# A change to a kernel

A Trainium2 kernel in raw Bass. Each change is traced through the code before it is run; then its result is given, and at the end why.

## The inputs

From the reference program:

~~~python
kernel_name = 'mk_audio_tower_d1_tok_audfeat256_r4_9af0e5'
~~~

The reference program's inputs, by name, type and shape:

~~~text
x: float32 [128, 125, 64]
L0_tok_w: float32 [5, 1, 64]
L0_tok_b: float32 [64]
L0_tok_gamma: float32 [64]
L0_tok_beta: float32 [64]
L0_tok_alpha: float32 [64]
L0_attn_A_log: float32 [16]
L0_attn_D_param: float32 [64]
L0_attn_scale: float32 [64]
L0_attn_W_dt: float32 [64, 64]
L0_attn_b_dt: float32 [64]
L0_attn_W_B: float32 [16, 64]
L0_attn_b_B: float32 [16]
L0_attn_W_C: float32 [16, 64]
L0_attn_b_C: float32 [16]
L0_ffn_Wr: float32 [64, 64]
L0_ffn_br: float32 [64]
L0_ffn_W1: float32 [64, 64, 128]
L0_ffn_b1: float32 [64, 128]
L0_ffn_W2: float32 [64, 128, 64]
L0_ffn_b2: float32 [64, 64]
~~~

## The kernel

This version passes the check below.

~~~python
from contextlib import ExitStack
import concourse.bass as bass
from concourse import mybir
F32 = mybir.dt.float32
I32 = mybir.dt.int32
U32 = mybir.dt.uint32
ALU = mybir.AluOpType
ACT = mybir.ActivationFunctionType
ET = mybir.EngineType
AX_X = mybir.AxisListType.X
P = 128
T_IN = 125
C = 64
TAPS = 5
L = 63
GL = 7
NG = L // GL
CHUNKS = 3
GPC = NG // CHUNKS
CL = GL * GPC
N = 16
S = L + 1
DC = 16
NDC = C // DC
U = DC * S
BANK = 512
E = 64
HID = 128
TOK = P * L
ROW = 68
TILES = L + E - 1
PAIRS = TILES // 2
UNIT = 3
EPS_GN = 0.001
EPS_LN = 1e-05
DT_MIN = 1e-19
DT_RESTART = 1e18
NPROJ = C + 2 * N
DVE_HC = (5, 13)
NV = len(DVE_HC)
NPL = N - NV
H_CR, HCV_CR, HCP_CR, ADD_CR, G_CR, H2_CR = 4, 1, 1, 2, 1, 1
RING = 4
WRING = 7
YRING = 4
WROW = HID + 2 * C + 1
def dve_upto(k):
    return sum(j in DVE_HC for j in range(k + 1)) - sum(j + N in DVE_HC for j in range(k + 1, 0))
def pool_upto(k):
    return k + 1 - dve_upto(k)
class Chain:
    def __init__(self, eng, sem, at=0):
        self.eng, self.sem, self.at = eng, sem, at
    def link(self, ins):
        ins.then_inc(self.sem, 1)
        self.at = self.at + 1
        self.eng.wait_ge(self.sem, self.at)
def build(nc, x, w, b, gamma, beta, alpha, A_log, D_param, scale, W_dt, b_dt, W_B, b_B, W_C, b_C,
          Wr, br, W1, b1, W2, b2, out):
    sorted_rows = [nc.dram_tensor(f"sorted_rows{k}", (TILES * P, C), F32, kind="Internal").ap() for k in range(2)]
    expert_out = [nc.dram_tensor(f"expert_out{k}", (TILES * P, C), F32, kind="Internal").ap() for k in range(2)]
    packed = nc.dram_tensor("packed", (E, P, WROW), F32, kind="Internal").ap()
    with ExitStack() as ctx:
        def sb(name, shape, dt=F32):
            return ctx.enter_context(nc.sbuf_tensor(name, shape, dt))
        def sem(name):
            return ctx.enter_context(nc.semaphore(name))
        XPAIRS = L + 2
        x_w1 = sb("x_w1", [P, XPAIRS * P])
        hg = sb("hg", [P, L, C])
        xp1 = sb("xp1", [P, L, ROW])
        dt_t = sb("dt_t", [P, C * S])
        xt = sb("xt", [P, XPAIRS * P])
        us_lg = sb("us_lg", [P, C * S])
        bc = sb("bc", [P, 2 * N, S])
        w_ring = sb("w_ring", [P, 4, U])
        hh_ring = sb("hh_ring", [P, 5, U])
        ident = sb("ident", [P, P])
        ident2 = sb("ident2", [P, C])
        ones = sb("ones", [P, P])
        tri = sb("tri", [P, P])
        wconv = sb("wconv", [P, 3, C])
        wcol = sb("wcol", [P, 3])
        wst = sb("wst", [NPROJ, C + 1])
        wcat = sb("wcat", [C + 1, NPROJ])
        wr = sb("wr", [C + 1, E])
        vecs = sb("vecs", [P, 6, C])
        a_log = sb("a_log", [P, N])
        a_exp = sb("a_exp", [P, 4, N])
        eps = sb("eps", [P, 3])
        stats = sb("stats", [P, NG, 6])
        gn = sb("gn", [P, 4])
        ln_s = sb("ln_s", [P, 4, CL])
        pad_rows = sb("pad_rows", [P, 2 * UNIT * C])
        mx = sb("mx", [P, L, 8])
        mi = sb("mi", [P, L, 8], U32)
        top = sb("top", [P, 7, L])
        iota_e = sb("iota_e", [P, E])
        iota_e_i = sb("iota_e_i", [P, E], I32)
        seg = sb("seg", [P, 3, CHUNKS, E])
        small = sb("small", [P, 7, E])
        small_i = sb("small_i", [P, E], I32)
        lstat = sb("lstat", [P, L, 6])
        lsm = sb("lsm", [P, 7, L])
        gate2 = sb("gate2", [P, L])
        slot_i = sb("slot_i", [P, 2, L], I32)
        tile_no_i = sb("tile_no_i", [P, 1], I32)
        tile_no = sb("tile_no", [P, 1])
        tile_e = sb("tile_e", [P, 2])
        te = sb("te", [1, 2 * P], I32)
        uT = xt[0:C + 1, 0:3 * GL * P].rearrange("p (k n) -> p k n", k=3)
        dt = dt_t[:, :]
        tmp = xt[:, 0:C * S]
        up = xt[:, C * S:2 * C * S]
        us3 = us_lg[:, :].rearrange("p (d s) -> p d s", s=S)
        logits = us_lg[:, 0:L * E].rearrange("p (l e) -> p l e", e=E)
        hh_flat = hh_ring[:, :, :].rearrange("p k n -> p (k n)")
        gtmp = hh_flat[:, 0:CL * C].rearrange("p (l d) -> p l d", d=C)
        mask = [v.rearrange("p (c e l) -> p c e l", c=CHUNKS, l=CL)
                for v in (hh_flat[:, 0:E * L], xt[:, C * S:C * S + E * L])]
        w_flat = w_ring[:, :, :].rearrange("p k n -> p (k n)")
        cen = w_flat[:, 0:2 * CL * C].rearrange("p (k l d) -> p k l d", k=2, d=C)
        sq = w_flat[:, 2 * CL * C:3 * CL * C].rearrange("p (l d) -> p l d", d=C)
        rank = [v.rearrange("p (c e l) -> p c e l", c=CHUNKS, l=CL) for v in (w_flat[:, 0:E * L], xt[:, 0:E * L])]
        o = WRING * 2 * WROW
        w_in = x_w1[:, 0:o].rearrange("p (k t n) -> p k t n", k=WRING, n=WROW)
        rows_in = x_w1[:, o:o + RING * UNIT * P].rearrange("p (k q n) -> p k q n", k=RING, n=P)
        o += RING * UNIT * P
        xT_e = x_w1[:, o:o + 2 * P].rearrange("p (k n) -> p k n", k=2)
        o += 2 * P
        hT_e = x_w1[:, o:o + 4 * P].rearrange("p (k t n) -> p k t n", k=2, n=P)
        o += 4 * P
        y_e = x_w1[:, o:o + YRING * 2 * C].rearrange("p (k t d) -> p k t d", k=YRING, d=C)
        y1 = xt[:, 0:L * C].rearrange("p (l d) -> p l d", d=C)
        y2 = xt[:, L * C:2 * L * C].rearrange("p (l d) -> p l d", d=C)
        ps = ctx.enter_context(nc.psum_tensor("ps", [P, 8, BANK], F32))
        def banks(a, n):
            return ps[:, a:a + n, :].rearrange("p k n -> p (k n)")
        s_x = [sem(f"s_x{g}") for g in range(NG)]
        s_settled = sem("s_settled")
        s_xready = sem("s_xready")
        s_vecs = sem("s_vecs")
        s_wcol = sem("s_wcol")
        s_wproj = sem("s_wproj")
        s_moew = sem("s_moew")
        s_pack = sem("s_pack")
        s_padw = sem("s_padw")
        s_zero = sem("s_zero")
        s_pool = sem("s_pool")
        s_ident = sem("s_ident")
        s_consts = sem("s_consts")
        s_wconv = sem("s_wconv")
        s_xT = sem("s_xT")
        s_xTc = sem("s_xTc")
        s_conv = sem("s_conv")
        s_y = sem("s_y")
        s_wT = sem("s_wT")
        s_wcat = sem("s_wcat")
        s_dve = sem("s_dve")
        s_act = sem("s_act")
        s_gnvar = sem("s_gnvar")
        s_gnsd = sem("s_gnsd")
        s_cen = sem("s_cen")
        s_sq = sem("s_sq")
        s_var = sem("s_var")
        s_sd = sem("s_sd")
        s_ln = sem("s_ln")
        s_uT = sem("s_uT")
        s_uTc = sem("s_uTc")
        s_proj = sem("s_proj")
        s_projc = sem("s_projc")
        s_us = sem("s_us")
        s_aexp = sem("s_aexp")
        s_acols = sem("s_acols")
        s_bdiv = sem("s_bdiv")
        s_lnp = sem("s_lnp")
        s_dt = sem("s_dt")
        s_r0 = sem("s_r0")
        s_up = sem("s_up")
        s_w = sem("s_w")
        s_th = sem("s_th")
        s_dA = sem("s_dA")
        s_g = sem("s_g")
        s_b = sem("s_b")
        s_h = sem("s_h")
        s_hcv = sem("s_hcv")
        s_hcp = sem("s_hcp")
        s_skip = sem("s_skip")
        s_add = sem("s_add")
        s_h2 = sem("s_h2")
        s_lg = sem("s_lg")
        s_lgc = sem("s_lgc")
        s_ediff = sem("s_ediff")
        s_eexp = sem("s_eexp")
        s_gate = sem("s_gate")
        s_stat = sem("s_stat")
        s_std = sem("s_std")
        s_nmr = sem("s_nmr")
        s_ln2 = sem("s_ln2")
        s_cnt = sem("s_cnt")
        s_tot = sem("s_tot")
        s_te = sem("s_te")
        s_off = sem("s_off")
        s_teT = sem("s_teT")
        s_tei = sem("s_tei")
        s_slot = sem("s_slot")
        s_disp = [sem(f"s_disp{k}") for k in range(2)]
        s_rows = [sem(f"s_rows{k}") for k in range(RING)]
        s_win = [sem(f"s_win{k}") for k in range(WRING)]
        s_rT = sem("s_rT")
        s_rTc = sem("s_rTc")
        s_hid = sem("s_hid")
        s_reluA = sem("s_reluA")
        s_reluB = sem("s_reluB")
        s_yps = sem("s_yps")
        s_yb = sem("s_yb")
        s_st = [sem(f"s_st{k}") for k in range(YRING)]
        s_yl = [[sem(f"s_yl{k}_{g}") for g in range(NG)] for k in range(2)]
        s_fin = sem("s_fin")
        s_out = sem("s_out")
        def h_buf(k):
            return hh_ring[:, k % 2, :].rearrange("p (d s) -> p d s", s=S)
        def hc_buf(k):
            return hh_ring[:, 2 + k % 2, :].rearrange("p (d s) -> p d s", s=S)
        def settle(eng):
            eng.sem_inc(s_settled, 1)
        def experts(engine, g):
            return nc.values_load_multi_w_load_instructions(te[0:1, bass.ds(g, 4)], engines=[engine],
                                                            min_val=0, max_val=E - 1, skip_runtime_bounds_check_because=
                                                            "te is a count of experts, clamped to E - 1")[1]
        block = ctx.enter_context(nc.Block())
        @block.sync
        def _(sp):
            flat = x.rearrange("b t c -> b (t c)")
            cut = [0] + [min((2 * GL * (g + 1) + 2), T_IN) for g in range(NG - 1)] + [T_IN]
            sp.dma_start(wcol[0:C, 0:1], w[4, 0, :].rearrange("(c a) -> c a", a=1)).then_inc(s_wcol, 16)
            for g in range(NG):
                a, z = cut[g] * C, cut[g + 1] * C
                sp.dma_start(x_w1[:, P + a:P + z], flat[:, a:z]).then_inc(s_x[g], 16)
            sp.dma_start(wst[0:C, 0:C], W_dt).then_inc(s_wproj, 16)
            sp.dma_start(wst[C:C + N, 0:C], W_B).then_inc(s_wproj, 16)
            sp.dma_start(wst[C + N:NPROJ, 0:C], W_C).then_inc(s_wproj, 16)
            sp.dma_start(wst[0:C, C:C + 1], b_dt.rearrange("(c a) -> c a", a=1)).then_inc(s_wproj, 16)
            sp.dma_start(wst[C:C + N, C:C + 1], b_B.rearrange("(c a) -> c a", a=1)).then_inc(s_wproj, 16)
            sp.dma_start(wst[C + N:NPROJ, C:C + 1], b_C.rearrange("(c a) -> c a", a=1)).then_inc(s_wproj, 16)
            for g in range(NG):
                sp.wait_ge(s_x[g], 16)
                sp.sem_inc(s_xready, 1)
            sp.wait_ge(s_pool, 5)
            for k in range(2):
                sp.dma_start(sorted_rows[k].rearrange("(p j t) r -> p j (t r)", p=P, t=2 * UNIT),
                             pad_rows[:, :].unsqueeze(1).broadcast_to([P, TILES // (2 * UNIT), 2 * UNIT * C])
                             ).then_inc(s_padw, 16)
            sp.dma_start(wr[0:C, :], Wr).then_inc(s_moew, 16)
            sp.dma_start(wr[C:C + 1, :], br.rearrange("(a e) -> a e", a=1)).then_inc(s_moew, 16)
            for s in range(2):
                sp.dma_start(packed[:, s * C:(s + 1) * C, 0:HID], W1).then_inc(s_pack, 16)
            sp.dma_start(packed[:, :, HID:HID + C], W2).then_inc(s_pack, 16)
            sp.dma_start(packed[:, :, HID + C:HID + 2 * C], b2.unsqueeze(1).broadcast_to([E, P, C])).then_inc(s_pack, 16)
            sp.dma_start(packed[:, :, HID + 2 * C:WROW], b1.unsqueeze(2), allow_slow_non_contiguous=True).then_inc(s_pack, 16)
            def load_weights(h, q, es):
                n = h * PAIRS + q
                if n >= WRING:
                    sp.wait_ge(s_yps, n - WRING + 1)
                    sp.wait_ge(s_yb, n - WRING + 1)
                for t in range(2):
                    sp.dma_start(w_in[:, n % WRING, t, :], packed[bass.ds(es[t], 1), :, :].rearrange("a p n -> (a p) n")
                                 ).then_inc(s_win[n % WRING], 16)
            def load_rows(h, u):
                n = h * (PAIRS // UNIT) + u
                if n >= RING:
                    sp.wait_ge(s_rT, UNIT * (n - RING + 1))
                sp.dma_start(rows_in[:, n % RING], sorted_rows[h][u * (2 * UNIT * P):(u + 1) * (2 * UNIT * P), :].rearrange(
                    "(t p) r -> p t r", t=2 * UNIT)).then_inc(s_rows[n % RING], 16)
            sp.wait_ge(s_pack, 16 * 5)
            sp.wait_ge(s_xT, NG)
            units = PAIRS // UNIT
            u = 0
            for n in range(2 * PAIRS):
                h, q = n // PAIRS, n % PAIRS
                while n >= WRING and u <= (n - WRING + 2) // UNIT + 1 and u < 2 * units:
                    if u % units == 0:
                        sp.wait_ge(s_disp[u // units], 16 * L)
                    load_rows(u // units, u % units)
                    u = u + 1
                if q == 0:
                    sp.wait_ge(s_tei, h + 1)
                if q % 2 == 0:
                    es = experts(ET.SP, h * P + 2 * q)
                load_weights(h, q, es[2 * (q % 2):2 * (q % 2) + 2])
            for g in range(NG):
                sp.wait_ge(s_fin, g + 1)
                sp.dma_start(out[:, g * GL:(g + 1) * GL, :], hg[:, g * GL:(g + 1) * GL, :]
                             ).then_inc(s_out, 16)
            sp.wait_ge(s_out, 16 * NG)
        @block.gpsimd
        def _(pool):
            ch = Chain(pool, s_pool)
            ch.link(pool.memset(ident[:, :], 0.0))
            ch.link(pool.memset(ident2[:, :], 0.0))
            pool.affine_select(out=ident[:, :], in_=ident[:, :], compare_op=ALU.not_equal, fill=1.0, base=0,
                               pattern=[[-1, P]], channel_multiplier=1).then_inc(s_ident, 1)
            for s in range(2):
                ch.link(pool.affine_select(out=ident2[:, :], in_=ident2[:, :], compare_op=ALU.not_equal,
                                           fill=1.0, base=-C * s, pattern=[[-1, C]], channel_multiplier=1))
            ch.link(pool.memset(pad_rows[:, :], 0.0))
            ch.link(pool.memset(ones[:, :], 1.0))
            ch.link(pool.memset(tri[:, :], 1.0))
            ch.link(pool.affine_select(out=tri[:, :], in_=tri[:, :], compare_op=ALU.is_gt, fill=0.0, base=0,
                                       pattern=[[1, P]], channel_multiplier=-1))
            pool.iota(iota_e_i[:, :], [[1, E]], base=0, channel_multiplier=0).then_inc(s_consts, 1)
            pool.iota(tile_no_i[:, :], [[P, 1]], base=0, channel_multiplier=1).then_inc(s_consts, 1)
            pool.memset(us3[:, :, 0:1], 0.0).then_inc(s_consts, 1)
            scale_b = vecs[:, 5, :].unsqueeze(2).broadcast_to([P, C, CL])
            pool.wait_ge(s_vecs, 16 * 6)
            for c in range(CHUNKS):
                pool.wait_ge(s_ln, c + 1)
                pool.tensor_tensor(us3[:, :, 1 + c * CL:1 + (c + 1) * CL],
                                   xp1[:, c * CL:(c + 1) * CL, 0:C].rearrange("p l d -> p d l"),
                                   scale_b, ALU.mult).then_inc(s_us, 1)
            up3 = up.rearrange("p (d s) -> p d s", s=S)
            def make_w(c, k):
                if k == 0:
                    pool.wait_ge(s_up, c + 1)
                pool.wait_ge(s_h, c * N + k + 1)
                settle(pool)
                pool.tensor_tensor(w_ring[:, k % 4, :].rearrange("p (d s) -> p d s", s=S),
                                   up3[:, bass.ds(c * DC, DC), :],
                                   bc[:, k:k + 1, :].broadcast_to([P, DC, S]), ALU.mult).then_inc(s_w, 1)
            def chunk(c, last):
                pool.wait_ge(s_add, c * (N + 1) + ADD_CR)
                settle(pool)
                pool.tensor_tensor(hh_ring[:, 4, :].rearrange("p (d s) -> p d s", s=S),
                                   us3[:, bass.ds(c * DC, DC), :],
                                   vecs[:, 4, bass.ds(c * DC, DC)].unsqueeze(2).broadcast_to([P, DC, S]),
                                   ALU.mult).then_inc(s_skip, 1)
                for k in range(N):
                    if k + 2 < N:
                        make_w(c, k + 2)
                    elif not last:
                        make_w(c + 1, k + 2 - N)
                    if k not in DVE_HC:
                        pool.wait_ge(s_h, c * N + k + 1 + H_CR)
                        pool.wait_ge(s_add, c * (N + 1) + k + ADD_CR)
                        pool.tensor_tensor(hc_buf(k), h_buf(k),
                                           bc[:, N + k:N + k + 1, :].broadcast_to([P, DC, S]),
                                           ALU.mult).then_inc(s_hcp, 1)
            pool.wait_ge(s_bdiv, 1)
            pool.wait_ge(s_us, CHUNKS)
            make_w(0, 0)
            make_w(0, 1)
            with pool.Fori(0, NDC - 1) as c:
                chunk(c, False)
            chunk(NDC - 1, True)
            pool.wait_ge(s_padw, 32)
            for k in range(2):
                for l in range(L):
                    if l % GL == 0:
                        if k == 0:
                            pool.wait_ge(s_ln2, l // GL + 1)
                        pool.wait_ge(s_slot, NG * k + l // GL + 1)
                    pool.indirect_dma_start(
                        out=sorted_rows[k], out_offset=bass.IndirectOffsetOnAxis(ap=slot_i[:, k, l:l + 1], axis=0),
                        in_=xp1[:, l, 0:C], in_offset=None).then_inc(s_disp[k], 16)
            for k, y in enumerate((y1, y2)):
                for j in range(YRING):
                    pool.wait_ge(s_st[j], 16 * (((k + 1) * PAIRS + YRING - 1 - j) // YRING))
                for l in range(L):
                    pool.indirect_dma_start(
                        out=y[:, l, :], out_offset=None, in_=expert_out[k],
                        in_offset=bass.IndirectOffsetOnAxis(ap=slot_i[:, k, l:l + 1], axis=0)
                    ).then_inc(s_yl[k][l // GL], 16)
        @block.tensor
        def _(pe):
            def x_transposes(g, k):
                pe.wait_ge(s_xready, g + 1)
                t = banks(2 * k, 2)
                for j in range(GL):
                    last = pe.transpose(t[:, j * P:(j + 1) * P],
                                        x_w1[:, (GL * g + 1 + j) * P:(GL * g + 2 + j) * P], ident[:, :])
                last.then_inc(s_xT, 1)
            def conv(g, k):
                o = ps[:, 6 + [0, 1, 0][k], :]
                for j in range(GL + 2):
                    lo, hi = max(j - 2, 0), min(j, GL - 1)
                    m = lo - (j - 2)
                    last = pe.matmul(o[:, lo * C:(hi + 1) * C], xt[:, (GL * g + j) * P:(GL * g + j + 1) * P],
                                     wconv[:, m:m + hi - lo + 1, :],
                                     start=(j == 0), stop=(j == GL + 1), skip_group_check=True)
                last.then_inc(s_conv, 1)
            pe.wait_ge(s_ident, 1)
            pe.wait_ge(s_zero, 4)
            x_transposes(0, 0)
            x_transposes(1, 1)
            pe.wait_ge(s_wconv, 3)
            for g in range(NG):
                k = g % GPC
                if g < NG - 2:
                    if g > 0:
                        pe.wait_ge(s_xTc, g)
                    x_transposes(g + 2, (k + 2) % 3)
                pe.wait_ge(s_xTc, min(g + 2, NG))
                if g > 0:
                    pe.wait_ge(s_y, g)
                conv(g, k)
            pe.wait_ge(s_wproj, 16 * 6)
            pe.transpose(ps[0:C + 1, 0, 0:NPROJ], wst[:, :], ident[0:NPROJ, 0:NPROJ]).then_inc(s_wT, 1)
            pe.wait_ge(s_wcat, 1)
            pe.wait_ge(s_y, NG)
            for c in range(CHUNKS):
                pe.wait_ge(s_ln, c + 1)
                if c > 0:
                    pe.wait_ge(s_uTc, GPC * c)
                for k in range(GPC):
                    if c > 0 and k + 1 < GPC:
                        pe.wait_ge(s_projc, GPC * (c - 1) + k + 2)
                    t = banks(2 * k, 2)
                    for j in range(GL):
                        last = pe.transpose(t[0:C + 1, j * P:(j + 1) * P],
                                            xp1[:, (GPC * c + k) * GL + j, 0:C + 1], ident[:, :])
                    last.then_inc(s_uT, 1)
                for k in range(GPC):
                    pe.wait_ge(s_uTc, GPC * c + k + 1)
                    g = GPC * c + k
                    if c > 0:
                        pe.wait_ge(s_projc, g - GPC + 1)
                    t = banks((2 * k + 6) % 8, 2)
                    for j in range(GL):
                        last = pe.matmul(t[:, j * P:j * P + NPROJ], uT[:, k, j * P:(j + 1) * P], wcat[:, :],
                                         start=True, stop=True)
                    last.then_inc(s_proj, 1)
            pe.wait_ge(s_projc, NG)
            with pe.Fori(0, NDC) as c:
                pe.wait_ge(s_h2, c + H2_CR)
                half = DC // 2
                for k in range(-1, N):
                    if k < 0:
                        pe.wait_ge(s_skip, c + 1)
                    elif k in DVE_HC:
                        pe.wait_ge(s_hcv, c * NV + dve_upto(k) + HCV_CR)
                    else:
                        pe.wait_ge(s_hcp, c * NPL + pool_upto(k) + HCP_CR)
                    buf = 4 if k < 0 else 2 + k % 2
                    for i in range(2):
                        last = pe.matmul(ps[:, i, :], ident[:, :], hh_ring[:, buf, i * BANK:(i + 1) * BANK],
                                         start=(k < 0), stop=(k == N - 1), skip_group_check=True)
                    last.then_inc(s_add, 1)
                    if k < 0:
                        for i in range(2):
                            pe.matmul(ps[:, i, :].rearrange("p (d s) -> p d s", s=S)[:, :, 1:S], ident[:, :],
                                      hg[:, :, bass.ds(c * DC + i * half, half)].rearrange("p l d -> p d l"),
                                      start=False, stop=False, skip_group_check=True)
            pe.wait_ge(s_moew, 16 * 2)
            pe.wait_ge(s_h2, NDC + H2_CR)
            def logits_of(g):
                pe.wait_ge(s_uTc, NG + g + 1)
                if g >= 2:
                    pe.wait_ge(s_lgc, g - 1)
                for j in range(GL):
                    last = pe.matmul(ps[:, 6 + g % 2, j * E:(j + 1) * E], uT[:, g % GPC, j * P:(j + 1) * P], wr[:, :],
                                     start=True, stop=True)
                last.then_inc(s_lg, 1)
            for g in range(NG):
                pe.wait_ge(s_ln2, g + 1)
                if g >= GPC:
                    pe.wait_ge(s_uTc, NG + g - GPC + 1)
                t = banks(2 * (g % GPC), 2)
                for j in range(GL):
                    last = pe.transpose(t[0:C + 1, j * P:(j + 1) * P], xp1[:, g * GL + j, 0:C + 1], ident[:, :])
                last.then_inc(s_uT, 1)
                if g > 0:
                    logits_of(g - 1)
            logits_of(NG - 1)
            for k in range(2):
                pe.wait_ge(s_cnt, k + 1)
                pe.wait_ge(s_uTc, 2 * NG)
                pe.matmul(ps[:, 0, 0:E], ones[:, :], small[:, 0, :], start=True, stop=True).then_inc(s_tot, 1)
                pe.matmul(ps[:, 1, 0:E], tri[:, :], small[:, 0, :], start=True, stop=True).then_inc(s_tot, 1)
                pe.wait_ge(s_te, k + 1)
                pe.transpose(ps[0:1, 2, 0:P], tile_e[:, k:k + 1], ident[:, :]).then_inc(s_teT, 1)
            pe.wait_ge(s_tei, 2)
            def rows_T(n):
                u = n // UNIT
                pe.wait_ge(s_rows[u % RING], 16 * (u // RING + 1))
                if n >= 2:
                    pe.wait_ge(s_rTc, n - 1)
                pe.transpose(ps[:, n % 2, 0:P], rows_in[:, u % RING, n % UNIT, :], ident[:, :]).then_inc(s_rT, 1)
            def hidden(n):
                pe.wait_ge(s_win[n % WRING], 32 * (n // WRING + 1))
                pe.wait_ge(s_rTc, n + 1)
                if n >= 2:
                    pe.wait_ge(s_reluA, n - 1)
                    pe.wait_ge(s_reluB, n - 1)
                for t in range(2):
                    last = pe.matmul(ps[:, 2 + 2 * (n % 2) + t, 0:P], w_in[t * C:(t + 1) * C, n % WRING, t, 0:HID],
                                     xT_e[t * C:(t + 1) * C, n % 2, :], start=True, stop=True)
                last.then_inc(s_hid, 1)
            def outputs(n):
                pe.wait_ge(s_reluA, n + 1)
                pe.wait_ge(s_reluB, n + 1)
                if n >= 2:
                    pe.wait_ge(s_yb, n - 1)
                for t in range(2):
                    last = pe.matmul(ps[:, 6 + n % 2, t * C:(t + 1) * C], hT_e[:, n % 2, t, :],
                                     w_in[:, n % WRING, t, HID:HID + C], start=True, stop=True)
                last.then_inc(s_yps, 1)
            rows_T(0)
            rows_T(1)
            hidden(0)
            for n in range(2 * PAIRS):
                if n + 2 < 2 * PAIRS:
                    rows_T(n + 2)
                if n + 1 < 2 * PAIRS:
                    hidden(n + 1)
                outputs(n)
        @block.scalar
        def _(act):
            act.dma_start(wcol[C:P, 1:2], w[3, 0, :].rearrange("(c a) -> c a", a=1)).then_inc(s_wcol, 16)
            act.dma_start(wcol[0:C, 1:2], w[2, 0, :].rearrange("(c a) -> c a", a=1)).then_inc(s_wcol, 16)
            act.dma_start(wcol[C:P, 2:3], w[1, 0, :].rearrange("(c a) -> c a", a=1)).then_inc(s_wcol, 16)
            act.dma_start(wcol[0:C, 2:3], w[0, 0, :].rearrange("(c a) -> c a", a=1)).then_inc(s_wcol, 16)
            for i, v in enumerate((b, gamma, beta, alpha, D_param, scale)):
                act.dma_start(vecs[:, i, :], v.rearrange("(a c) -> a c", a=1).broadcast_to([P, C])
                              ).then_inc(s_vecs, 16)
            act.dma_start(a_log[:, :], A_log.rearrange("(a c) -> a c", a=1).broadcast_to([P, N])
                          ).then_inc(s_aexp, 16)
            with act.Fori(0, CHUNKS) as c:
                for k in range(GPC):
                    g = GPC * c + k
                    act.wait_ge(s_xT, g + 1)
                    settle(act)
                    act.activation(xt[:, bass.ds((GL * g + 1) * P, GL * P)], banks(2 * k, 2)[:, 0:GL * P],
                                   ACT.Copy).then_inc(s_xTc, 1)
            act.wait_ge(s_wT, 1)
            act.activation(wcat[:, :], ps[0:C + 1, 0, 0:NPROJ], ACT.Copy).then_inc(s_wcat, 1)
            act.wait_ge(s_gnvar, 1)
            act.activation(gn[:, 2:3], gn[:, 1:2], ACT.Sqrt, bias=eps[:, 0:1]).then_inc(s_gnsd, 1)
            def square(n):
                act.wait_ge(s_cen, n + 1)
                if n > 0:
                    act.wait_ge(s_var, n)
                act.activation(sq, cen[:, n % 2], ACT.Square).then_inc(s_sq, 1)
            def deviation(n):
                act.wait_ge(s_var, n + 1)
                act.activation(ln_s[:, 2, :], ln_s[:, 1, :], ACT.Sqrt, scale=1.0 / C, bias=eps[:, 1:2]
                               ).then_inc(s_sd, 1)
            def uT_copies(n):
                for k in range(GPC):
                    act.wait_ge(s_uT, GPC * n + k + 1)
                    act.activation(uT[:, k, :], banks(2 * k, 2)[0:C + 1, 0:GL * P], ACT.Copy
                                   ).then_inc(s_uTc, 1)
            for n in range(CHUNKS):
                square(n)
                if n > 0:
                    uT_copies(n - 1)
                deviation(n)
            uT_copies(CHUNKS - 1)
            act.wait_ge(s_aexp, 16)
            act.activation(a_exp[:, 0, :], a_log[:, :], ACT.Exp).then_inc(s_acols, 1)
            act.wait_ge(s_projc, NG)
            ch = Chain(act, s_act)
            parts = [[v[:, c * U:(c + 1) * U] for v in (tmp, dt, up)] for c in range(NDC)]
            for t, d, r in parts:
                ch.link(act.activation(t, d, ACT.Abs))
                ch.link(act.activation(t, t, ACT.Exp, scale=-1.0))
            for t, d, r in parts:
                act.activation(t, t, ACT.Ln, bias=eps[:, 2:3]).then_inc(s_lnp, 1)
            for c, (t, d, r) in enumerate(parts):
                act.wait_ge(s_dt, c + 1)
                ch.link(act.activation(t, d, ACT.Ln))
            for t, d, r in parts:
                act.activation(r, t, ACT.Exp, scale=-1.0).then_inc(s_r0, 1)
            act.wait_ge(s_acols, 4)
            def sum_out(c):
                act.wait_ge(s_add, (c + 1) * (N + 1) + ADD_CR)
                settle(act)
                act.activation(hg[:, :, bass.ds(c * DC, DC)].rearrange("p l d -> p d l"),
                               banks(0, 2).rearrange("p (d s) -> p d s", s=S)[:, :, 1:S], ACT.Copy
                               ).then_inc(s_h2, 1)
            def exps(c, behind):
                for k in range(N):
                    d = dt[:, bass.ds(c * U, U)]
                    act.wait_ge(s_g, c * N + k + G_CR)
                    settle(act)
                    act.activation(banks(6, 2), d, ACT.Tanh, scale=a_exp[:, 2, k:k + 1]).then_inc(s_th, 1)
                    act.wait_ge(s_h, c * N + k - 1 + H_CR)
                    settle(act)
                    act.activation(banks(2 + 2 * (k % 2), 2), d, ACT.Exp, scale=a_exp[:, 1, k:k + 1]
                                   ).then_inc(s_dA, 1)
                    if k == 2 and behind:
                        sum_out(c - 1)
            exps(0, False)
            with act.Fori(1, NDC) as c:
                exps(c, True)
            sum_out(NDC - 1)
            def std(c):
                span = slice(CL * c, CL * (c + 1))
                act.wait_ge(s_stat, c + 1)
                act.activation(lsm[:, 4, span], lsm[:, 3, span], ACT.Sqrt, scale=1.0 / C, bias=eps[:, 1:2]
                               ).then_inc(s_std, 1)
            def norm(g):
                act.wait_ge(s_nmr, g // GPC + 1)
                for l in range(GL * g, GL * (g + 1)):
                    last = act.activation(xp1[:, l, 0:C], hg[:, l, :], ACT.Identity, scale=lsm[:, 5, l:l + 1],
                                          bias=lsm[:, 6, l:l + 1])
                last.then_inc(s_ln2, 1)
            def uT2_copy(g):
                act.wait_ge(s_uT, NG + g + 1)
                if g >= GPC:
                    act.wait_ge(s_lg, g - GPC + 1)
                act.activation(uT[:, g % GPC, :], banks(2 * (g % GPC), 2)[0:C + 1, 0:GL * P], ACT.Copy
                               ).then_inc(s_uTc, 1)
            def logits_copy(g):
                act.wait_ge(s_lg, g + 1)
                act.activation(logits[:, GL * g:GL * (g + 1), :],
                               ps[:, 6 + g % 2, 0:GL * E].rearrange("p (l n) -> p l n", n=E), ACT.Copy
                               ).then_inc(s_lgc, 1)
            std(0)
            norm(0)
            for g in range(NG + 1):
                if g % GPC == 0 and g // GPC + 1 < CHUNKS:
                    std(g // GPC + 1)
                if g + 1 < NG:
                    norm(g + 1)
                if g < NG:
                    uT2_copy(g)
                if g > 0:
                    logits_copy(g - 1)
            act.wait_ge(s_ediff, 1)
            act.activation(top[:, 1, :], top[:, 0, :], ACT.Exp).then_inc(s_eexp, 1)
            def xT_copy(n):
                act.wait_ge(s_rT, n + 1)
                if n >= 2:
                    act.wait_ge(s_hid, n - 1)
                act.activation(xT_e[:, n % 2, :], ps[:, n % 2, 0:P], ACT.Copy).then_inc(s_rTc, 1)
            def relu_A(n):
                act.wait_ge(s_win[n % WRING], 32 * (n // WRING + 1))
                act.wait_ge(s_hid, n + 1)
                if n >= 2:
                    act.wait_ge(s_yps, n - 1)
                act.activation(hT_e[:, n % 2, 0, :], ps[:, 2 + 2 * (n % 2), 0:P], ACT.Relu,
                               bias=w_in[:, n % WRING, 0, HID + 2 * C:WROW]).then_inc(s_reluA, 1)
            def store(n):
                h, q = n // PAIRS, n % PAIRS
                act.wait_ge(s_yb, n + 1)
                act.dma_start(expert_out[h][q * (2 * P):(q + 1) * (2 * P), :].rearrange("(t p) d -> p t d", t=2),
                              y_e[:, n % YRING]).then_inc(s_st[n % YRING], 16)
            xT_copy(0)
            xT_copy(1)
            relu_A(0)
            for n in range(2 * PAIRS):
                if n + 2 < 2 * PAIRS:
                    xT_copy(n + 2)
                if n + 1 < 2 * PAIRS:
                    relu_A(n + 1)
                if n > 0:
                    store(n - 1)
            store(2 * PAIRS - 1)
        @block.vector
        def _(dve):
            ch = Chain(dve, s_dve)
            dve.memset(x_w1[:, 0:P], 0.0).then_inc(s_zero, 1)
            dve.memset(xt[:, 0:P], 0.0).then_inc(s_zero, 1)
            dve.memset(xt[:, (L + 1) * P:(L + 2) * P], 0.0).then_inc(s_zero, 1)
            dve.memset(x_w1[:, P + T_IN * C:(L + 2) * P], 0.0).then_inc(s_zero, 1)
            for s, n in ((s_h, H_CR), (s_hcv, HCV_CR), (s_hcp, HCP_CR), (s_g, G_CR), (s_h2, H2_CR),
                         (s_add, ADD_CR)):
                dve.sem_inc(s, n)
            dve.memset(wcol[C:P, 0:1], 0.0).then_inc(s_dve, 1)
            dve.memset(eps[:, 0:1], EPS_GN).then_inc(s_dve, 1)
            dve.memset(eps[:, 1:2], EPS_LN).then_inc(s_dve, 1)
            dve.memset(eps[:, 2:3], 1.0).then_inc(s_dve, 1)
            dve.memset(dt.rearrange("p (d s) -> p d s", s=S)[:, :, 0:1], DT_RESTART).then_inc(s_dve, 1)
            dve.memset(bc[:, :, 0:1], 0.0).then_inc(s_dve, 1)
            ch.at = 6
            ch.link(dve.memset(xp1[:, :, C:C + 1], 1.0))
            dve.wait_ge(s_wcol, 16 * 5)
            dve.wait_ge(s_pool, 4)
            for m in range(3):
                dve.tensor_scalar(wconv[:, m, :], ident2[:, :], wcol[:, m:m + 1], None, ALU.mult
                                  ).then_inc(s_wconv, 1)
            dve.wait_ge(s_vecs, 16 * 6)
            with dve.Fori(0, CHUNKS) as c:
                for k in range(GPC):
                    g = GPC * c + k
                    dve.wait_ge(s_conv, g + 1)
                    y = hg[:, bass.ds(GL * g, GL), :]
                    dve.tensor_tensor(y, ps[:, 6 + [0, 1, 0][k], 0:GL * C].rearrange("p (l d) -> p l d", d=C),
                                      vecs[:, 0:1, :].broadcast_to([P, GL, C]), ALU.add).then_inc(s_y, 1)
                    dve.wait_ge(s_y, g + 1)
                    dve.bn_stats(stats[:, bass.ds(g, 1), :].rearrange("p a s -> p (a s)"),
                                 y.rearrange("p l d -> p (l d)")).then_inc(s_dve, 1)
            ch.at = 7 + NG
            dve.wait_ge(s_dve, ch.at)
            dve.bn_aggr(gn[:, 0:2], stats[:, :, :].rearrange("p g s -> p (g s)")).then_inc(s_gnvar, 1)
            dve.wait_ge(s_gnsd, 1)
            ch.link(dve.reciprocal(gn[:, 3:4], gn[:, 2:3]))
            def b_of(i):
                return vecs[:, i:i + 1, :].broadcast_to([P, CL, C])
            def group_norm(c):
                h = hg[:, CL * c:CL * (c + 1), :]
                ch.link(dve.scalar_tensor_tensor(out=h, in0=h, scalar=gn[:, 0:1], in1=b_of(1),
                                                 op0=ALU.subtract, op1=ALU.mult))
                ch.link(dve.scalar_tensor_tensor(out=h, in0=h, scalar=gn[:, 3:4], in1=b_of(2),
                                                 op0=ALU.mult, op1=ALU.add))
                ch.link(dve.scalar_tensor_tensor(out=gtmp, in0=h, scalar=0.0, in1=b_of(3),
                                                 op0=ALU.min, op1=ALU.mult))
                ch.link(dve.scalar_tensor_tensor(out=h, in0=h, scalar=0.0, in1=gtmp,
                                                 op0=ALU.max, op1=ALU.add))
            def centre(n, c):
                if n > 0:
                    dve.wait_ge(s_cen, n)
                h = hg[:, CL * c:CL * (c + 1), :]
                ch.link(dve.tensor_reduce(ln_s[:, 0, :], h, AX_X, ALU.add))
                ch.link(dve.tensor_scalar(ln_s[:, 3, :], ln_s[:, 0, :], 1.0 / C, None, ALU.mult))
                dve.tensor_tensor(cen[:, n % 2], h, ln_s[:, 3, :].unsqueeze(2).broadcast_to([P, CL, C]), ALU.subtract
                                  ).then_inc(s_cen, 1)
            def normalise(n, c):
                dve.wait_ge(s_sq, n + 1)
                dve.tensor_reduce(ln_s[:, 1, :], sq, AX_X, ALU.add).then_inc(s_var, 1)
                dve.wait_ge(s_sd, n + 1)
                ch.link(dve.reciprocal(ln_s[:, 0, :], ln_s[:, 2, :]))
                dve.wait_ge(s_cen, n + 1)
                dve.tensor_tensor(xp1[:, CL * c:CL * (c + 1), 0:C], cen[:, n % 2],
                                  ln_s[:, 0, :].unsqueeze(2).broadcast_to([P, CL, C]), ALU.mult
                                  ).then_inc(s_ln, 1)
                dve.wait_ge(s_ln, n + 1)
            def proj_copies(c):
                for g in range(GPC * c, GPC * (c + 1)):
                    dve.wait_ge(s_proj, g + 1)
                    t = banks((2 * (g % GPC) + 6) % 8, 2)[:, 0:GL * P].rearrange("p (l n) -> p l n", n=P)
                    dve.tensor_copy(dt.rearrange("p (d s) -> p d s", s=S)[:, :, 1 + GL * g:1 + GL * (g + 1)],
                                    t[:, :, 0:C].rearrange("p l n -> p n l")).then_inc(s_dve, 1)
                    dve.tensor_copy(bc[:, :, 1 + GL * g:1 + GL * (g + 1)],
                                    t[:, :, C:NPROJ].rearrange("p l n -> p n l")).then_inc(s_projc, 1)
                    ch.at = ch.at + 1
            group_norm(0)
            for c in range(CHUNKS):
                centre(c, c)
                if c + 1 < CHUNKS:
                    group_norm(c + 1)
                normalise(c, c)
                if c > 0:
                    proj_copies(c - 1)
            proj_copies(CHUNKS - 1)
            dve.wait_ge(s_projc, NG)
            dve.wait_ge(s_acols, 1)
            dve.tensor_scalar(a_exp[:, 1, :], a_exp[:, 0, :], -1.0, None, ALU.mult).then_inc(s_acols, 1)
            dve.tensor_scalar(a_exp[:, 2, :], a_exp[:, 0, :], -0.5, None, ALU.mult).then_inc(s_acols, 1)
            dve.reciprocal(a_exp[:, 3, :], a_exp[:, 0, :]).then_inc(s_acols, 1)
            dve.wait_ge(s_acols, 4)
            dve.tensor_tensor(bc[:, 0:N, :], bc[:, 0:N, :], a_exp[:, 3, :].unsqueeze(2).broadcast_to([P, N, S]),
                              ALU.mult).then_inc(s_bdiv, 1)
            dve.wait_ge(s_us, CHUNKS)
            parts = [[v[:, c * U:(c + 1) * U] for v in (tmp, dt, up, us_lg)] for c in range(NDC)]
            for c, (t, d, r, u) in enumerate(parts):
                dve.wait_ge(s_lnp, c + 1)
                ch.link(dve.scalar_tensor_tensor(out=d, in0=d, scalar=0.0, in1=t, op0=ALU.max, op1=ALU.add))
                dve.tensor_scalar(d, d, DT_MIN, None, ALU.max).then_inc(s_dt, 1)
            dve.wait_ge(s_dt, NDC)
            for c, (t, d, r, u) in enumerate(parts):
                dve.wait_ge(s_r0, c + 1)
                ch.link(dve.tensor_tensor(t, d, r, ALU.mult))
                ch.link(dve.scalar_tensor_tensor(out=t, in0=t, scalar=-2.0, in1=r, op0=ALU.add, op1=ALU.mult))
                dve.tensor_tensor(r, t, u, ALU.mult).then_inc(s_up, 1)
            def times_tanh(i, k):
                wv = w_ring[:, k % 4, :]
                dve.wait_ge(s_w, i + 1)
                dve.wait_ge(s_th, i + 1)
                dve.tensor_tensor(wv, banks(6, 2), wv, ALU.mult).then_inc(s_g, 1)
            def times_c(c, k):
                dve.wait_ge(s_h, c * N + k + 1 + H_CR)
                dve.wait_ge(s_add, c * (N + 1) + k + ADD_CR)
                dve.tensor_tensor(hc_buf(k), h_buf(k), bc[:, N + k:N + k + 1, :].broadcast_to([P, DC, S]),
                                  ALU.mult).then_inc(s_hcv, 1)
            def ssm_chunk(c, last):
                for k in range(N):
                    i = c * N + k
                    wv = w_ring[:, k % 4, :]
                    dA = banks(2 + 2 * (k % 2), 2)
                    dve.wait_ge(s_dA, i + 1)
                    dve.wait_ge(s_g, i + 1 + G_CR)
                    dve.scalar_tensor_tensor(out=wv, in0=dA, scalar=1.0, in1=wv, op0=ALU.add, op1=ALU.mult
                                             ).then_inc(s_b, 1)
                    if k + 1 < N or not last:
                        times_tanh(i + 1, k + 1)
                    if k - 1 in DVE_HC:
                        times_c(c, k - 1)
                    if (k - 2) % N in DVE_HC:
                        dve.wait_ge(s_hcv, c * NV + dve_upto(k - 2) + HCV_CR)
                    else:
                        dve.wait_ge(s_hcp, c * NPL + pool_upto(k - 2) + HCP_CR)
                    dve.wait_ge(s_b, i + 1)
                    dve.tensor_tensor_scan(hh_ring[:, k % 2, :], dA, wv, 0.0, ALU.mult, ALU.add
                                           ).then_inc(s_h, 1)
                if N - 1 in DVE_HC:
                    times_c(c, N - 1)
            times_tanh(0, 0)
            with dve.Fori(0, NDC - 1) as c:
                ssm_chunk(c, False)
            ssm_chunk(NDC - 1, True)
            dve.wait_ge(s_h2, NDC + H2_CR)
            dve.wait_ge(s_consts, 3)
            def stats_of(c):
                for l in range(CL * c, CL * (c + 1)):
                    dve.bn_stats(lstat[:, l, :], hg[:, l, :]).then_inc(s_dve, 1)
                ch.at = ch.at + CL
                dve.wait_ge(s_dve, ch.at)
                span = slice(CL * c, CL * (c + 1))
                even, odd = lstat[:, span, 1], lstat[:, span, 4]
                dve.tensor_tensor(lsm[:, 0, span], even, odd, ALU.add).then_inc(s_dve, 1)
                dve.tensor_tensor(lsm[:, 2, span], lstat[:, span, 2], lstat[:, span, 5], ALU.add).then_inc(s_dve, 1)
                ch.at = ch.at + 2
                ch.link(dve.tensor_tensor(lsm[:, 1, span], even, odd, ALU.subtract))
                ch.link(dve.scalar_tensor_tensor(out=lsm[:, 1, span], in0=lsm[:, 1, span], scalar=C / 4.0,
                                                 in1=lsm[:, 1, span], op0=ALU.mult, op1=ALU.mult))
                dve.tensor_tensor(lsm[:, 3, span], lsm[:, 1, span], lsm[:, 2, span], ALU.add).then_inc(s_stat, 1)
            def scales_of(c):
                span = slice(CL * c, CL * (c + 1))
                dve.wait_ge(s_std, c + 1)
                ch.link(dve.reciprocal(lsm[:, 5, span], lsm[:, 4, span]))
                dve.scalar_tensor_tensor(out=lsm[:, 6, span], in0=lsm[:, 0, span], scalar=-0.5, in1=lsm[:, 5, span],
                                         op0=ALU.mult, op1=ALU.mult).then_inc(s_nmr, 1)
            stats_of(0)
            for c in range(CHUNKS):
                if c + 1 < CHUNKS:
                    stats_of(c + 1)
                scales_of(c)
            dve.tensor_copy(iota_e[:, :], iota_e_i[:, :]).then_inc(s_dve, 1)
            dve.tensor_copy(tile_no[:, :], tile_no_i[:, :]).then_inc(s_dve, 1)
            ch.at = ch.at + 2
            def rank_of(k, c):
                span = slice(CL * c, CL * (c + 1))
                ch.link(dve.tensor_copy(top[:, 2 + k, span], mi[:, span, k]))
                m = mask[k][:, c]
                ch.link(dve.tensor_tensor(m, iota_e[:, :].unsqueeze(2).broadcast_to([P, E, CL]),
                                          top[:, 2 + k:3 + k, span].broadcast_to([P, E, CL]), ALU.is_equal))
                flat = m.rearrange("p e l -> p (e l)")
                ch.link(dve.tensor_tensor_scan(rank[k][:, c].rearrange("p e l -> p (e l)"), flat, flat, 0.0,
                                               ALU.add, ALU.max))
            def choose(c):
                for g in range(GPC * c, GPC * (c + 1)):
                    dve.wait_ge(s_lgc, g + 1)
                    for l in range(GL * g, GL * (g + 1)):
                        dve.max(mx[:, l, :], logits[:, l, :]).then_inc(s_dve, 1)
                    ch.at = ch.at + GL
                    dve.wait_ge(s_dve, ch.at)
                    for l in range(GL * g, GL * (g + 1)):
                        dve.max_index(mi[:, l, :], mx[:, l, :], logits[:, l, :]).then_inc(s_dve, 1)
                    ch.at = ch.at + GL
                dve.wait_ge(s_dve, ch.at)
                rank_of(0, c)
            upto, cnt, base = (seg[:, i] for i in range(3))
            tot, tot01, tiles, ends, before, zero, under = (small[:, i, :] for i in range(7))
            ch.link(dve.memset(zero, 0.0))
            def place(k):
                ch.link(dve.tensor_copy(upto, rank[k][:, :, :, CL - 1]))
                dve.tensor_copy(cnt[:, :, 0:1], upto[:, :, 0:1]).then_inc(s_dve, 1)
                ch.at = ch.at + 1
                ch.link(dve.tensor_tensor(cnt[:, :, 1:E], upto[:, :, 1:E], upto[:, :, 0:E - 1], ALU.subtract))
                ch.link(dve.tensor_tensor(tot01, cnt[:, 0], cnt[:, 1], ALU.add))
                dve.tensor_tensor(tot, tot01, cnt[:, 2], ALU.add).then_inc(s_cnt, 1)
                ch.link(dve.tensor_tensor(base, cnt, upto, ALU.subtract))
                dve.tensor_tensor(base[:, 1], base[:, 1], cnt[:, 0], ALU.add).then_inc(s_dve, 1)
                dve.tensor_tensor(base[:, 2], base[:, 2], tot01, ALU.add).then_inc(s_dve, 1)
                ch.at = ch.at + 2
                dve.wait_ge(s_tot, 2 * k + 2)
                ch.link(dve.tensor_scalar(small_i[:, :], ps[:, 0, 0:E], float(P - 1), None, ALU.add))
                ch.link(dve.tensor_scalar(small_i[:, :], small_i[:, :], P.bit_length() - 1, None,
                                          ALU.logical_shift_right))
                ch.link(dve.tensor_copy(tiles, small_i[:, :]))
                ch.link(dve.tensor_tensor_scan(ends, tiles, zero, 0.0, ALU.add, ALU.add))
                ch.link(dve.tensor_tensor(before, ends, tiles, ALU.subtract))
                ch.link(dve.scalar_tensor_tensor(out=before, in0=before, scalar=float(P), in1=ps[:, 1, 0:E],
                                                 op0=ALU.mult, op1=ALU.add))
                ch.link(dve.scalar_tensor_tensor(out=base, in0=base, scalar=-1.0,
                                                 in1=before.unsqueeze(1).broadcast_to([P, CHUNKS, E]),
                                                 op0=ALU.add, op1=ALU.add))
                for g in range(NG):
                    c, a = g // GPC, GL * (g % GPC)
                    r, m = rank[k][:, c, :, a:a + GL], mask[k][:, c, :, a:a + GL]
                    span = slice(GL * g, GL * (g + 1))
                    ch.link(dve.tensor_tensor(r, r, base[:, c].unsqueeze(2).broadcast_to([P, E, GL]), ALU.add))
                    ch.link(dve.tensor_tensor(m, m, r, ALU.mult))
                    ch.link(dve.tensor_reduce(top[:, 6, span], m.rearrange("p e l -> p l e"), AX_X, ALU.add))
                    dve.tensor_copy(slot_i[:, k, span], top[:, 6, span]).then_inc(s_slot, 1)
                ch.link(dve.tensor_scalar(under, ends, tile_no[:, 0:1], None, ALU.is_le))
                dve.tensor_reduce(tile_e[:, k:k + 1], under, AX_X, ALU.add).then_inc(s_te, 1)
                dve.wait_ge(s_teT, k + 1)
                dve.tensor_scalar(te[:, k * P:(k + 1) * P], ps[0:1, 2, 0:P], float(E - 1), None, ALU.min
                                  ).then_inc(s_tei, 1)
                dve.wait_ge(s_slot, NG * (k + 1))
            for c in range(CHUNKS):
                choose(c)
            place(0)
            dve.tensor_tensor(top[:, 0, :], mx[:, :, 1], mx[:, :, 0], ALU.subtract).then_inc(s_ediff, 1)
            for c in range(CHUNKS):
                rank_of(1, c)
            place(1)
            dve.wait_ge(s_eexp, 1)
            ch.link(dve.tensor_scalar(top[:, 4, :], top[:, 1, :], 1.0, None, ALU.add))
            ch.link(dve.reciprocal(top[:, 5, :], top[:, 4, :]))
            ch.link(dve.tensor_tensor(gate2[:, :], top[:, 1, :], top[:, 5, :], ALU.mult))
            def relu_B(n):
                dve.wait_ge(s_win[n % WRING], 32 * (n // WRING + 1))
                dve.wait_ge(s_hid, n + 1)
                if n >= 2:
                    dve.wait_ge(s_yps, n - 1)
                dve.tensor_scalar(hT_e[:, n % 2, 1, :], ps[:, 3 + 2 * (n % 2), 0:P],
                                  w_in[:, n % WRING, 1, HID + 2 * C:WROW], 0.0, ALU.add, ALU.max
                                  ).then_inc(s_reluB, 1)
            def biased(n):
                k = n % YRING
                if n >= YRING:
                    dve.wait_ge(s_st[k], 16 * (n // YRING))
                dve.wait_ge(s_yps, n + 1)
                dve.tensor_tensor(y_e[:, k], ps[:, 6 + n % 2, 0:2 * C].rearrange("p (t d) -> p t d", d=C),
                                  w_in[:, n % WRING, :, HID + C:HID + 2 * C], ALU.add).then_inc(s_yb, 1)
            relu_B(0)
            for n in range(2 * PAIRS):
                if n + 1 < 2 * PAIRS:
                    relu_B(n + 1)
                biased(n)
            for k, (y, gate) in enumerate(((y1, top[:, 5, :]), (y2, gate2[:, :]))):
                for g in range(NG):
                    span = slice(GL * g, GL * (g + 1))
                    h = hg[:, span, :]
                    dve.wait_ge(s_yl[k][g], 16 * GL)
                    ch.link(dve.tensor_tensor(y[:, span, :], y[:, span, :],
                                              gate[:, span].unsqueeze(2).broadcast_to([P, GL, C]), ALU.mult))
                    ins = dve.tensor_tensor(h, h, y[:, span, :], ALU.add)
                    if k == 0:
                        ch.link(ins)
                    else:
                        ins.then_inc(s_fin, 1)
_INS = ["x", "L0_tok_w", "L0_tok_b", "L0_tok_gamma", "L0_tok_beta", "L0_tok_alpha", "L0_attn_A_log",
        "L0_attn_D_param", "L0_attn_scale", "L0_attn_W_dt", "L0_attn_b_dt", "L0_attn_W_B", "L0_attn_b_B",
        "L0_attn_W_C", "L0_attn_b_C", "L0_ffn_Wr", "L0_ffn_br", "L0_ffn_W1", "L0_ffn_b1", "L0_ffn_W2",
        "L0_ffn_b2"]
def kernel(**inputs):
    import numpy as _np
    import concourse.bacc as _bacc
    from concourse import mybir as _mybir
    from concourse.bass_utils import run_bass_kernel_spmd as _run
    nc = _bacc.Bacc("TRN2", target_bir_lowering=False, num_devices=1)
    arrays, args = {}, []
    for name in _INS:
        a = _np.ascontiguousarray(inputs[name])
        arrays[f"in_{name}"] = a
        args.append(nc.dram_tensor(f"in_{name}", a.shape, _mybir.dt.from_np(a.dtype), kind="ExternalInput").ap())
    args.append(nc.dram_tensor("out_dram", (P, L, C), F32, kind="ExternalOutput").ap())
    build(nc, *args)
    r = _run(nc, [arrays], core_ids=[0])
    return r.results[0]["out_dram"]
~~~

## The check

Each version is built for the chip and then run in the instruction-level simulator with its race detector on. The run must end, and the outputs must be finite and agree with the reference within bounds. A version can fail by a data race, a semaphore race, a deadlock, NaN or inf, wrong values, a read of memory that it has not written, or a refusal by the build. The simulator fills memory that was never written with NaN and refuses most reads of bytes that still belong to an earlier tile.

## Change 1, to the kernel above

~~~diff
--- before.py
+++ after.py
@@ -2,6 +2,7 @@
 import concourse.bass as bass
 from concourse import mybir
 F32 = mybir.dt.float32
+BF16 = mybir.dt.bfloat16
 I32 = mybir.dt.int32
 U32 = mybir.dt.uint32
 ALU = mybir.AluOpType
@@ -79,6 +80,7 @@
         ident2 = sb("ident2", [P, C])
         ones = sb("ones", [P, P])
         tri = sb("tri", [P, P])
+        spin = sb("spin", [P, BANK], BF16)
         wconv = sb("wconv", [P, 3, C])
         wcol = sb("wcol", [P, 3])
         wst = sb("wst", [NPROJ, C + 1])
@@ -149,6 +151,7 @@
         s_pool = sem("s_pool")
         s_ident = sem("s_ident")
         s_consts = sem("s_consts")
+        s_spin = sem("s_spin")
         s_wconv = sem("s_wconv")
         s_xT = sem("s_xT")
         s_xTc = sem("s_xTc")
@@ -311,6 +314,7 @@
             pool.iota(iota_e_i[:, :], [[1, E]], base=0, channel_multiplier=0).then_inc(s_consts, 1)
             pool.iota(tile_no_i[:, :], [[P, 1]], base=0, channel_multiplier=1).then_inc(s_consts, 1)
             pool.memset(us3[:, :, 0:1], 0.0).then_inc(s_consts, 1)
+            pool.memset(spin[:, :], 1.0).then_inc(s_spin, 1)
             scale_b = vecs[:, 5, :].unsqueeze(2).broadcast_to([P, C, CL])
             pool.wait_ge(s_vecs, 16 * 6)
             for c in range(CHUNKS):
@@ -504,6 +508,9 @@
                     last = pe.matmul(ps[:, 6 + n % 2, t * C:(t + 1) * C], hT_e[:, n % 2, t, :],
                                      w_in[:, n % WRING, t, HID:HID + C], start=True, stop=True)
                 last.then_inc(s_yps, 1)
+            def keep_clock(n):
+                pe.matmul(ps[:, n % 2, P:BANK], spin[:, 0:P], spin[:, P:BANK], start=True, stop=True)
+            pe.wait_ge(s_spin, 1)
             rows_T(0)
             rows_T(1)
             hidden(0)
@@ -512,6 +519,7 @@
                     rows_T(n + 2)
                 if n + 1 < 2 * PAIRS:
                     hidden(n + 1)
+                keep_clock(n)
                 outputs(n)
         @block.scalar
         def _(act):
~~~

### Trace

1. The diff, hunk by hunk.
- Adds the dtype name `BF16`.
- Adds SBUF tensor `spin` [128, 512] bf16, 1024 bytes per partition.
- Adds semaphore `s_spin`.
- GpSimd writes all of `spin` with 1.0 and increments `s_spin` by 1, after the third `s_consts` increment.
- PE gains `keep_clock(n)`, a matmul into `ps[:, n % 2, P:BANK]`, and one `pe.wait_ge(s_spin, 1)` before `rows_T(0)`.
- `keep_clock(n)` is called in the main loop between `hidden(n + 1)` and `outputs(n)`.

2. Space. Big tensors in bytes: 33280 + 16128 + 17136 + 16384 + 33280 + 16384 + 8192 + 16384 + 20480 = 177648. Constants, weights, `vecs`, `stats`, `ln_s` and `pad_rows` bring 185092; `mx`, `mi`, `top` 190888; the expert counters 195752; `lstat` through `te` 200824. With `spin` the sum is 201848, against about 208 KiB = 212992. It fits.

3. Is `spin` written before it is read? The memset covers columns 0 to 511 and carries `.then_inc(s_spin, 1)`. PE waits for 1 before the first `keep_clock`. No other line increments or clears `s_spin`, so that wait has a single meaning. The memset stands ahead of `pool.wait_ge(s_vecs, 16 * 6)`, on nothing that PE must supply, so it cannot stall the program.

4. Operand legality. Stationary `spin[:, 0:P]` is 128x128 bf16, moving `spin[:, P:BANK]` is 128x384 bf16, both in SBUF. The output is fp32, 384 columns, 1536 bytes, from byte 512 to 2048 of one bank. One matmul inside one bank is legal.

5. Do the new bytes overlap live ones? `rows_T` writes `ps[:, n % 2, 0:P]`, columns 0 to 127; `keep_clock` writes 128 to 511. `start=True` clears bits, not data, and every transpose and matmul in these banks is a complete group, so no partial sum is lost. Nobody reads columns 128 to 511 in this phase. The values stay right as far as bytes go.

6. Does another engine use the same bank at the same time? The Trainium skill's PSUM page says a TensorE write and a ScalarE access to one bank and quadrant collide even at disjoint columns, and are not arbitrated. So the ordering of `keep_clock(n)` against readers of bank n % 2 matters. The reader is `act.activation(xT_e[:, n % 2, :], ps[:, n % 2, 0:P], ACT.Copy).then_inc(s_rTc, 1)`.

7. Trip n = 0 by hand. `rows_T(2)` waits `s_rTc` >= 1, writes bank 0, and raises `s_rT` to 3. `hidden(1)` waits `s_win[1]` >= 32 and `s_rTc` >= 2, which is copies 0 and 1 only. `keep_clock(0)` then writes bank 0 with no wait. On ACT, `xT_copy(2)` needs `s_rT` >= 3 and `s_hid` >= 1; both can hold before `keep_clock(0)` runs. It reads bank 0. Its completion is `s_rTc` = 3, and the first PE wait for 3 is in `hidden(2)`, one trip later. Nothing orders the two accesses in either direction.

8. Could `hidden(1)` or the ACT side close it? `hidden(1)` has `s_reluA`/`s_reluB` waits only from n >= 2, and for n + 1 = 2 they ask for relu 0. ACT issues `xT_copy(n + 2)` before `relu_A(n + 1)`, and `outputs(n)`, which needs `s_reluA` >= n + 1, comes after `keep_clock(n)`. A wait on relu n covers ACT work ahead of `relu_A(n)`, namely copies up to n + 1, not copy n + 2.

9. Middle trip n = 10: `rows_T(12)` in bank 0, `hidden(11)` waits `s_rTc` >= 12 (copies 0 to 11), `keep_clock(10)` writes bank 0, copy 12 reads bank 0. The same gap remains. In the last two trips, n = 124 and 125, no `rows_T` is issued, and the `s_rTc` >= n + 1 wait of `hidden(n)` covers the last reader of that bank. So 124 of 126 trips are exposed.

10. Do the existing PE writes avoid this? `rows_T(n)` waits `s_rTc` >= n - 1 before touching its bank, `outputs` waits `s_yb`, `hidden` waits both relus: each bank's reader is finished first. `keep_clock` alone lacks such a wait. The earlier DVE reads of banks 0 and 1 in `place` are behind `pe.wait_ge(s_tei, 2)`.

11. Weighing. Space, dtype, initialisation and semaphores hold, and the bytes written are dead. The unordered pair of TensorE write and ScalarE read on bank 0, from trip 0 on, is the one fault, and short PE work between `rows_T(2)` and `keep_clock(0)` makes overlap likely. The version is expected to be stopped by a PSUM bank conflict between `keep_clock(0)` and `xT_copy(2)`.

Verdict before the run: it fails with a data race (chance of passing: 8 in 100).

### Result

The version failed with a data race.

~~~text
PsumBankConflict: PSUM bank conflict (core 0): Activation READ(ps) and the earlier PE WRITE(ps) both use PSUM bank 0, partitions 0-31, and nothing orders them: the earlier instruction is PE instruction #555 and engine Activation is only synchronized with PE instructions through #552.
Prior Instruction I-4037 :  PE Matmult out=[dt.float32@ps_set+128:[[4096, 128], [1, 384]]] in=[dt.bfloat16@spin_set+128:[[512, 128], [1, 384]], dt.bfloat16@spin_set:[[512, 128], [1, 128]]] start_tensor_calc=True stop_tensor_calc=True tile_size=(128, 128) tile_position=(0, 0) 
Current Instruction I-6439 : ACT Activation wait:S[s_hid]>=1 out=[dt.float32@x_w1_set+5134:[[8320, 128], [1, 128]]] in=[dt.float32@ps_set:[[4096, 128], [1, 128]], 0, 1, 0] func=ActivationFunctionType.Copy  update:S[s_rTc]++1
~~~

## Trying a fix

Step 7 found this: PE #555 is `keep_clock(0)` writing bank 0, and the Activation read is `xT_copy(2)`, synchronized only through #552. The matmul needs a bank whose reader has finished: `outputs(n)`'s bank, behind its `s_yb` wait, keeps the call's place.

~~~diff
--- before.py
+++ after.py
@@ -510,5 +510,7 @@
                 last.then_inc(s_yps, 1)
             def keep_clock(n):
-                pe.matmul(ps[:, n % 2, P:BANK], spin[:, 0:P], spin[:, P:BANK], start=True, stop=True)
+                if n >= 2:
+                    pe.wait_ge(s_yb, n - 1)
+                pe.matmul(ps[:, 6 + n % 2, P:BANK], spin[:, 0:P], spin[:, P:BANK], start=True, stop=True)
             pe.wait_ge(s_spin, 1)
             rows_T(0)
~~~

`s_yb` >= n - 1 puts `keep_clock(n)` after `biased(n - 2)`, the bank's last reader; `biased(n)` waits for `s_yps` from the later `outputs(n)`. For n = 0 and 1 the old `logits_copy` reads are covered by `s_tei` and `s_rTc`. `outputs` uses columns 0 to 127 only, in complete groups. The early wait adds no cycle, since `biased(n - 2)` needs only earlier PE work. The remaining risk is a hidden second fault, which looks small. Chance of passing: 93 in 100.

The patched version passed the check.

The pass confirms that the PSUM conflict is gone and that the early `s_yb` wait causes no deadlock; the patched version was not run on a chip. One sentence of the try is too narrow: from n = 6 on, `biased(n - 2)` also waits on `s_st` for `store(n - 6)`. That store needs only earlier PE work as well, so there is still no cycle. The patch cures the fault, keeping the matmul and its place. It gives up some freedom: `keep_clock(n)` now waits for `biased(n - 2)`. Calling it before `rows_T(n + 2)` in bank n % 2 would need no new wait: `hidden(n)` has waited for copy n.

## Why change 1 failed

The deciding rule is on the Trainium skill's PSUM page: accesses of two engines to one bank and quadrant must be ordered, even at disjoint columns. Before the change, `rows_T` was the only writer of banks 0 and 1 here, and its `s_rTc` wait and `s_rT` increment ordered each access pair. A chip would be harmed when the accesses overlap: the page gives status 1004 and mostly wrong reads.

The trace in hindsight. The forecast before the run of the change was right. Step 7 decided it, and step 8 ruled out the relu waits as a closing edge; both hold. The sum in step 2 and the 124 exposed trips in step 9 recount correctly. The result confirms the unordered pair in trip 0; the later trips rest on the code and are not shown by the message. Step 11's "makes overlap likely" is a timing guess, unneeded since the checker objects to the missing order. The patched version's pass agrees with step 10: in the new bank the matmul waits for the previous reader, as the other PE writes do, and the next reader waits for the later `outputs(n)`.

To carry over. When a dummy matmul is added to unused columns of a PSUM bank, check that it is ordered after the bank's previous accesses, reads or writes, by other engines and before their next ones; disjoint columns do not separate accesses within one bank and quadrant.
